# A change to a kernel

A Trainium2 kernel in Tile. Each change is traced through the code before it is run; then its result is given, and at the end why.

## The inputs

From the reference program:

~~~python
kernel_name = 'mk_adaln_ffn_d1_seqx_r2_f89b1b'
~~~

The reference program's inputs, by name, type and shape:

~~~text
x: float32 [8, 1024, 512]
cond_512: float32 [8, 256]
L0_cond_weight: float32 [512, 512]
L0_cond_bias: float32 [512]
L0_cond_affine_w: float32 [512, 256]
L0_cond_affine_b: float32 [512]
L0_ffn_router_w: float32 [64, 512]
L0_ffn_e_bias: float32 [64]
L0_ffn_gate_w: float32 [64, 512, 256]
L0_ffn_up_w: float32 [64, 512, 256]
L0_ffn_down_w: float32 [64, 256, 512]
L0_ffn_sh_gate_w: float32 [512, 1024]
L0_ffn_sh_up_w: float32 [512, 1024]
L0_ffn_sh_down_w: float32 [1024, 512]
~~~

## The kernel

This version passes the check below. Parts that the changes do not touch are left out, as marked.

~~~python
from contextlib import ExitStack
import numpy as np
import concourse.bacc as bacc
import concourse.bass as bass
import concourse.tile as tile
from concourse import mybir
from concourse._compat import with_exitstack
from concourse.bass_utils import run_bass_kernel_spmd
F32 = mybir.dt.float32
F32R = mybir.dt.float32r
I32 = mybir.dt.int32
AF = mybir.ActivationFunctionType
ALU = mybir.AluOpType
AX = mybir.AxisListType
ET = mybir.EngineType
PSUM = bass.MemoryType.PSUM
IOA = bass.IndirectOffsetOnAxis
P = 128
B, L, C = 8, 1024, 512
N = B * L
WD = 256
E, K, H, HS = 64, 8, 256, 1024
G, EPG, TG = 8, 8, 4
TT = 512
NT = N // TT
NB = N // P
KC = C // P
HC = HS // P
IT = 256
NU = N * K // IT
NI = NU + E
NSB = NI * 2
NTRASH = 2 * P
TBITS = 6
BIG = 1.0e30
C_ID, C_TRI, C_FOLD, C_CUM, C_ONE, C_IOTA = 0, 128, 256, 320, 384, 512
C_END = C_IOTA + NI
def _consts():
    c = np.zeros((P, C_END), np.float32)
    c[:, C_ID:C_ID + P] = np.eye(P)
    c[:, C_TRI:C_TRI + P] = np.triu(np.ones((P, P)), 1)
    c[:, C_FOLD:C_FOLD + E] = np.vstack([np.eye(E), np.eye(E)])
    c[:E, C_CUM:C_CUM + E] = np.triu(np.ones((E, E)))
    c[:, C_ONE:C_ONE + P] = 1.0
    c[:, C_IOTA:C_END] = np.arange(NI)[None, :]
    return c
@with_exitstack
def body(ctx, tc, xT, x, condT, wT, vecs, affT, rwT, ebias, wexp, shgu, shdn, cst, out):
    nc = tc.nc
    V, S, PE, GP, SP = nc.vector, nc.scalar, nc.tensor, nc.gpsimd, nc.sync
    def sub(o, a, b):
        V.tensor_tensor(o, a, b, ALU.subtract)
    def split(hi, lo, src):
        S.copy(hi, src)
        sub(lo, src, hi.bitcast(F32))
    y_d = nc.dram_tensor("y_d", [N + NTRASH, C], F32).ap()
    yT_d = nc.dram_tensor("yT_d", [NT, P, KC * TT], F32).ap()
    tab_d = nc.dram_tensor("tab_d", [P * NSB, 2], I32).ap()
    pp = ctx.enter_context(tc.tile_pool(name="pp", bufs=1, reuse_waits="tile"))
    cs = pp.tile([P, C_END], F32, name="cs")
    ident = cs[:, C_ID:C_ID + P]
    ones = cs[:, C_ONE:C_ONE + P]
    idr = pp.tile([P, P], F32R, name="idr")
    tokw = pp.tile([P, NSB, 2], I32, name="tokw")
    iexp = pp.tile([1, NI], I32, name="iexp")
    tbit = pp.tile([P, 8], I32, name="tbit")
    dctx = ExitStack()
    rp = dctx.enter_context(tc.tile_pool(name="rp", bufs=1, reuse_waits="tile"))
    sw = dctx.enter_context(tc.tile_pool(name="sw", bufs=1, reuse_waits="tile"))
    yp = dctx.enter_context(tc.tile_pool(name="yp", bufs=6, reuse_waits="tile"))
    hp = dctx.enter_context(tc.tile_pool(name="hp", bufs=2, reuse_waits="tile"))
    psg = dctx.enter_context(tc.tile_pool(name="psg", bufs=3, space=PSUM, reuse_waits="tile"))
    score = rp.tile([P, NB, E], F32, name="score")
    mask = rp.tile([P, E, NB], F32, name="mask")
    ebb = rp.tile([P, E], F32, name="ebb")
# ... lines 76 to 78 left out
    def gate_up(j, c):
        yh, yl = ys[j]
        pr = []
        for q in range(2):
            p_ = psg.tile([P, TT], F32, name="gu")
            n = 0
            for k in range(KC):
                for w_, y_ in ((guh[c], yh), (guh[c], yl), (gul[c], yh)):
                    PE.matmul(p_, lhsT=w_[:, q * KC + k], rhs=y_[k], start=n == 0, stop=n == 3 * KC - 1)
                    n += 1
            pr.append(p_)
        hb[j, c] = pr
    def hidden(j, c):
        pr = hb[j, c]
        h = hp.tile([P, TT], F32, name="h")
        hh = hp.tile([P, TT], F32R, name="hh")
        hl = hp.tile([P, TT], F32R, name="hl")
        S.activation(h, pr[0], AF.Silu)
        V.tensor_tensor(h, h, pr[1], ALU.mult)
        split(hh, hl, h)
        hb[j, c] = (hh, hl)
    gur = {}
    def fetch_gu(hc, stage, bufs):
        gur[hc] = stage.tile([P, 2 * KC, P], F32, name="gur", bufs=bufs)
        SP.dma_start(gur[hc], shgu[hc])
    def load_gu(hc):
        raw = gur.pop(hc)
        guh[hc] = sw_of(hc).tile([P, 2 * KC, P], F32R, name=f"guh{hc}")
        gul[hc] = sw_of(hc).tile([P, 2 * KC, P], F32R, name=f"gul{hc}")
        split(guh[hc], gul[hc], raw)
    pools = {}
    def sw_of(hc):
        return sw if hc < len(GUA) else pools["swb"]
    NBC = 8
    GUA = (1, 2, 13)
    RMA = 4
    rank0 = rp.tile([P, NBC, G, G], F32, name="rank0")
    V.memset(rank0, 0.0)
    def route_mask(c):
        bs = slice(c * NBC, (c + 1) * NBC)
        sb = rp.tile([P, NBC, E], F32, name="sb")
        e1 = rp.tile([P, NBC, E], F32, name="e1")
        V.tensor_tensor(sb, score[:, bs], ebb.unsqueeze(1).to_broadcast([P, NBC, E]), ALU.add)
        s4 = sb.rearrange("p b (g j) -> p (b g) j", j=EPG)
        e4 = e1.rearrange("p b (g j) -> p (b g) j", j=EPG)
        NG = NBC * G
        m1 = rp.tile([P, NG], F32, name="m1")
        m2 = rp.tile([P, NG], F32, name="m2")
        cn = rp.tile([P, NG], F32, name="cn")
        V.tensor_reduce(m1, s4, axis=AX.X, op=ALU.max)
        yield 1.3
        V.tensor_tensor(e4, s4, m1.unsqueeze(2).to_broadcast([P, NG, EPG]), ALU.is_equal)
        V.tensor_reduce(cn, e4, axis=AX.X, op=ALU.add)
        yield 1.3
        V.scalar_tensor_tensor(e4, e4, -BIG, s4, ALU.mult, ALU.add)
        V.tensor_reduce(m2, e4, axis=AX.X, op=ALU.max)
        yield 1.3
        V.tensor_scalar(cn, cn, 1.5, -BIG, ALU.is_lt, ALU.mult)
        V.tensor_tensor(cn, cn, m1, ALU.add)
        V.tensor_tensor(m2, m2, cn, ALU.max)
        V.tensor_tensor(m1, m1, m2, ALU.add)
        gs = m1.rearrange("p (b g) -> p b g", g=G)
        for g in range(G):
            if g:
                V.tensor_tensor(rank0[:, :, g, :g], gs[:, :, :g], gs[:, :, g:g + 1].to_broadcast([P, NBC, g]), ALU.is_ge)
            if g < G - 1:
                V.tensor_tensor(rank0[:, :, g, g + 1:], gs[:, :, g + 1:], gs[:, :, g:g + 1].to_broadcast([P, NBC, G - 1 - g]), ALU.is_gt)
            if g == 3:
                yield 0.8
        yield 0.8
        V.tensor_reduce(cn, rank0.rearrange("p b g j -> p (b g) j"), axis=AX.X, op=ALU.add)
        V.tensor_scalar(cn, cn, TG - 0.5, -BIG, ALU.is_gt, ALU.mult)
        yield 1
        V.tensor_tensor(s4, s4, cn.unsqueeze(2).to_broadcast([P, NG, EPG]), ALU.add)
        yield 0.7
        v8 = rp.tile([P, NBC, 8], F32, name="v8")
        for b in range(NBC):
            V.max(v8[:, b], sb[:, b])
            V.match_replace(e1[:, b], v8[:, b], sb[:, b], -2.0 * BIG)
            if b == NBC // 2:
                yield 1.2
        yield 1.2
        V.tensor_scalar(mask[:, :, bs].rearrange("p e b -> p b e"), e1, -1.5 * BIG, None, ALU.is_lt)
        yield 0.7
    with ExitStack() as actx:
        wa = actx.enter_context(tc.tile_pool(name="wa", bufs=1, reuse_waits="tile"))
        xa = actx.enter_context(tc.tile_pool(name="xa", bufs=2, reuse_waits="tile"))
        psa = actx.enter_context(tc.tile_pool(name="psa", bufs=1, space=PSUM, reuse_waits="tile"))
        xs, xhl, st = {}, {}, {}
        af = xa.tile([P, 2, C], F32, name="af", tag="yf")
        SP.dma_start(af, affT.rearrange("(k p) o -> p k o", p=P))
        cd = wa.tile([P, 2, B], F32, name="cd")
        S.dma_start(cd, condT.rearrange("(k p) b -> p k b", p=P))
        vc = wa.tile([P, 2, KC], F32, name="vc")
        S.dma_start(vc, vecs)
        wr = xa.tile([P, KC, C], F32, name="wr", tag="yf")
        wv = wT.rearrange("(k p) o -> k p o", p=P)
        def load_x(j):
            xs[j] = [xa.tile([P, TT], F32, name="xr", bufs=6) for _ in range(KC)]
            for k in range(KC):
                SP.dma_start(xs[j][k], xT[j, :, k * TT:(k + 1) * TT])
        xs[0] = [xa.tile([P, TT], F32, name="xr", bufs=6) for _ in range(KC)]
# ... lines 181 to 183 left out
        rr = wa.tile([P, KC, E], F32, name="rr")
# ... lines 185 to 188 left out
        ps0 = psa.tile([P, KC, B], F32, name="psm")
# ... lines 190 to 192 left out
        sty = wa.tile([P, KC, B], F32, name="sty")
        for m in range(KC):
            V.tensor_scalar(sty[:, m], ps0[:, m], 1.0 / 16.0, vc[:, 1, m:m + 1], ALU.mult, ALU.add)
        wh = wa.tile([P, KC, C], F32R, name="wh")
        wl = wa.tile([P, KC, C], F32R, name="wl")
        rhl = wa.tile([P, KC, 2, E], F32R, name="rhl")
        dc = wa.tile([P, KC, B], F32, name="dc")
        def demodulation():
            sty2 = wa.tile([P, KC, B], F32, name="sty2")
            V.tensor_tensor(sty2, sty, sty, ALU.mult)
            w2 = xa.tile([P, KC, C], F32, name="w2", tag="yt")
            for k in range(KC):
                V.tensor_tensor(w2[:, k], wr[:, k], wr[:, k], ALU.mult)
            ps1 = psa.tile([P, KC, B], F32, name="psm")
# ... lines 207 to 209 left out
            vv = wa.tile([P, KC, B], F32, name="vv")
            t0 = wa.tile([P, KC, B], F32, name="t0")
# ... lines 212 to 219 left out
        z = xa.tile([P, C], F32, name="z", tag="yt")
# ... lines 221 to 224 left out
        def split_x(j, k):
            b = j * TT // L
            if k == 0:
                xhl[j] = ([], [])
            if j == 0:
                split(wh[:, k], wl[:, k], wr[:, k])
            h = xa.tile([P, TT], F32R, name="xh", bufs=6)
            l = xa.tile([P, TT], F32R, name="xl", bufs=6)
            S.activation(h, xs[j][k], AF.Copy, scale=sty[:, k, b:b + 1])
            V.scalar_tensor_tensor(l, xs[j][k], sty[:, k, b:b + 1], h.bitcast(F32), ALU.mult, ALU.subtract)
            xhl[j][0].append(h)
            xhl[j][1].append(l)
        pys = {}
        def cond(j, m):
            hs, ls = xhl[j]
            if m == 0:
                st[j] = (xa.tile([P, KC, TT], F32, name="yf"), [], [])
            yf, yh, yl = st[j]
            yh.append(yp.tile([P, TT], F32R, name="yh"))
            yl.append(yp.tile([P, TT], F32R, name="yl"))
            py = psa.tile([P, TT], F32, name="py", bufs=3)
# ... lines 246 to 251 left out
        def cond_out(j, m):
            b = j * TT // L
            yf, yh, yl = st[j]
            py = pys.pop((j, m))
            S.activation(yf[:, m], py, AF.Identity, bias=vc[:, 0, m:m + 1], scale=dc[:, m, b:b + 1])
            V.tensor_scalar(yf[:, m], yf[:, m], 256.0, -256.0, ALU.min, ALU.max)
            S.copy(yh[m], yf[:, m])
        def cond_lo(j, m):
            yf, yh, yl = st[j]
            sub(yl[m], yf[:, m], yh[m].bitcast(F32))
            rows(j, m)
            if j < NT - 1:
                SP.dma_start(yT_d[j, :, m * TT:(m + 1) * TT], yf[:, m])
        lts = {}
        def logits(j):
            yf, yh, yl = st[j]
            plt = psa.tile([P, TT], F32, name="plt")
            n = 0
            for k in range(KC):
                for y_ in (yh, yl):
                    PE.matmul(plt, lhsT=rhl[:, k].rearrange("p a e -> p (a e)"), rhs=y_[k], start=n == 0, stop=n == 2 * KC - 1)
                    n += 1
            lts[j] = xa.tile([P, TT], F32, name="lt")
            S.copy(lts[j], plt)
        yts = {}
        def rows(j, m):
            if m == 0:
                yts[j] = xa.tile([P, TT // 32, KC, 32], F32, name="yt")
            yt = yts[j]
            V.transpose(yt[:, :, m], st[j][0][:, m].rearrange("p (t a) -> p t a", a=32))
            if m == KC - 1:
                for q in range(4):
                    SP.dma_start(
                        y_d[j * TT:(j + 1) * TT, q * P:(q + 1) * P].rearrange("(t a) c -> a t c", a=32),
                        yt[32 * q:32 * q + 32].rearrange("p t m b -> p t (m b)"),
                    )
        def scores(j):
            plg = psa.tile([P, 4, 2, E], F32, name="psm")
            for s in range(4):
                PE.transpose(plg[:, s].rearrange("p a e -> p (a e)"), lts[j][:, s * P:(s + 1) * P], ident)
            lg = xa.tile([P, 4, E], F32, name="lg")
            S.copy(lg, plg[:, :, 0])
            V.tensor_tensor(lg, lg, plg[:, :, 1], ALU.add)
            S.activation(score[:, 4 * j:4 * j + 4], lg, AF.Sigmoid)
            del st[j]
            del lts[j]
        def masks():
            for c in range(RMA):
                for cost in route_mask(c):
                    yield cost
        rgen = masks()
        with tc.manual_schedule(engines={ET.PE, ET.Activation, ET.DVE}):
            for k in range(KC):
                split_x(0, k)
            for j in range(NT):
# ... lines 307 to 311 left out
                for m in range(KC):
                    cond(j, m)
                    if j == 0 and m == 0:
                        demodulation()
                    for k in ((0,), (1,), (), (2, 3))[m] if more else ():
                        split_x(j + 1, k)
                    cond_out(j, m)
                    if j or m:
                        cond_lo(j - (m == 0), (m - 1) % KC)
                    if m == 1 and j >= 2:
                        scores(j - 2)
                    if j >= 4:
                        next(rgen, None)
                if j:
                    logits(j - 1)
# ... lines 327 to 337 left out
    with ExitStack() as bctx:
        pools["swb"] = bctx.enter_context(tc.tile_pool(name="swb", bufs=1, reuse_waits="tile"))
        xb = bctx.enter_context(tc.tile_pool(name="xb", bufs=2, reuse_waits="tile"))
        psb = bctx.enter_context(tc.tile_pool(name="psb", bufs=1, space=PSUM, reuse_waits="tile"))
        sbt = bctx.enter_context(tc.tile_pool(name="sbt", bufs=1, reuse_waits="tile"))
        dnh, dnl = {}, {}
        def fetch_dn(hc):
            gur["d", hc] = xb.tile([P, C], F32, name="dnr", tag="gur")
            SP.dma_start(gur["d", hc], shdn[hc * P:(hc + 1) * P])
        def load_dn(hc):
            raw = gur.pop(("d", hc))
            dnh[hc] = pools["swb"].tile([P, C], F32R, name=f"dnh{hc}")
            dnl[hc] = pools["swb"].tile([P, C], F32R, name=f"dnl{hc}")
            split(dnh[hc], dnl[hc], raw)
        def route_slots():
            for c in range(RMA, NB // NBC):
                for cost in route_mask(c):
                    yield cost
            rt = sbt.tile([P, E], F32, name="rt")
            for a in range(0, E, 16):
                V.tensor_reduce(rt[:, a:a + 16], mask[:, a:a + 16], axis=AX.X, op=ALU.add)
                yield 1.1
            ps = psb.tile([P, 512], F32, name="ps")
            ecnt = sbt.tile([E, 8], F32, name="ecnt")
            eci = sbt.tile([E, 1], I32, name="eci")
            PE.matmul(ps[:E, 0:1], lhsT=rt, rhs=ones[:, 0:1], start=True, stop=True)
            V.tensor_scalar(ecnt[:, 0:1], ps[:E, 0:1], float(IT - 1), None, ALU.add)
            V.tensor_copy(eci, ecnt[:, 0:1])
            V.tensor_scalar(eci, eci, 8, None, ALU.logical_shift_right)
            V.tensor_copy(ecnt[:, 1:2], eci)
            yield 1.5
            PE.matmul(ps[:E, 1:2], lhsT=cs[:E, C_CUM:C_CUM + E], rhs=ecnt[:, 1:2], start=True, stop=True)
            PE.matmul(ps[:, 2:3], lhsT=ones[:E], rhs=ecnt[:, 1:2], start=True, stop=True)
            V.tensor_copy(ecnt[:, 2:3], ps[:E, 1:2])
            ti = sbt.tile([P, 2], I32, name="ti")
            tb = sbt.tile([P, 2, 8], I32, name="tb")
            gp = sbt.tile([P, 8], F32, name="gp")
            gs = sbt.tile([P, 8], F32, name="gs")
            V.tensor_scalar(ti[:, 0:1], ps[:, 2:3], float(-NU), None, ALU.add)
            off = 0
            for b in range(TBITS - 1, -1, -1):
                V.tensor_scalar(tbit[:, b:b + 1], ti[:, 0:1], b, 1, ALU.logical_shift_right, ALU.bitwise_and)
                V.tensor_scalar(tb[:, 0, b:b + 1], ti[:, 0:1], b + 1, b + 1, ALU.logical_shift_right, ALU.logical_shift_left)
                V.tensor_scalar(tb[:, 1, b:b + 1], tb[:, 0, b:b + 1], -2.0, 2.0 * off, ALU.mult, ALU.add)
                off += 1 << b
            V.tensor_copy(gp[:, :TBITS], tb[:, 0, :TBITS])
            V.tensor_tensor(gs[:, :TBITS], tb[:, 1, :TBITS], tbit[:, :TBITS], ALU.mult)
            V.tensor_tensor(ecnt[:, 3:4], ecnt[:, 2:3], ecnt[:, 1:2], ALU.subtract)
            V.tensor_scalar(ecnt[:, 3:4], ecnt[:, 3:4], float(IT), None, ALU.mult)
            dg = sbt.tile([E, E], F32, name="dg")
            V.tensor_scalar(dg, ident[:E, :E], ecnt[:, 3:4], None, ALU.mult)
            ic = sbt.tile([E, NI], F32, name="ic")
            V.tensor_scalar(ic[:, :NU], cs[:E, C_IOTA:C_IOTA + NU], ecnt[:, 2:3], None, ALU.is_ge)
            off = NU
            for b in range(TBITS - 1, -1, -1):
                n = 1 << b
                V.tensor_scalar(ic[:, off:off + n], cs[:E, C_IOTA + NU:C_IOTA + NU + n], gp[:E, b:b + 1], ecnt[:, 2:3], ALU.add, ALU.is_ge)
                off += n
            V.memset(ic[:, off:], 0.0)
            yield 3
            PE.matmul(ps[:, 64:128], lhsT=cs[:, C_TRI:C_TRI + P], rhs=rt, start=True, stop=True)
            PE.matmul(ps[:, 128:192], lhsT=ones[:E], rhs=dg, start=True, stop=True)
            PE.matmul(ps[:1, 192:192 + NI], lhsT=ones[:E, 0:1], rhs=ic, start=True, stop=True)
            bs = sbt.tile([P, E], F32, name="bs")
            ec = sbt.tile([P, E], F32, name="ec")
            V.tensor_scalar(iexp, ps[:1, 192:192 + NI], float(E - 1), None, ALU.min)
            V.tensor_tensor_scan(ec, ones[:, 0:1].to_broadcast([P, E]), rt, 0.0, ALU.mult, ALU.add)
            V.tensor_tensor(bs, rt, ec, ALU.subtract)
            V.tensor_tensor(bs, bs, ps[:, 64:128], ALU.add)
            V.tensor_tensor(bs, bs, ps[:, 128:192], ALU.add)
            yield 1
            last = 0.0
            car = sbt.tile([P, 8], F32, name="car")
            for i, a in enumerate(range(0, E, 8)):
                sc = rp.tile([P, 8, NB], F32, name="sc", tag="sb")
                scf = sc.rearrange("p e b -> p (e b)")
                mk = mask[:, a:a + 8]
                V.tensor_tensor_scan(scf, ones[:, 0:1].to_broadcast([P, 8 * NB]), mk.rearrange("p e b -> p (e b)"), last, ALU.mult, ALU.add)
                V.tensor_copy(car[:, i:i + 1], scf[:, 8 * NB - 1:])
                last = car[:, i:i + 1]
                V.tensor_tensor(sc, sc, bs[:, a:a + 8].unsqueeze(2).to_broadcast([P, 8, NB]), ALU.add)
                V.tensor_tensor(mk, mk, sc, ALU.mult)
                yield 1.9
            twa = tokw[:, :N * K // P].rearrange("p (c b k) w -> p c b k w", b=8, k=K)
            ada = sbt.tile([P, NB // 8, 8, K], I32, name="ada")
            for c in range(NB // 8):
                bl = slice(c * 8, (c + 1) * 8)
                mv = mask[:, :, bl].rearrange("p e b -> p b e")
                p8 = sbt.tile([P, 8, 8], F32, name="p8")
                for b in range(8):
                    V.max(p8[:, b], mv[:, b])
                yield 1.1
                w8 = sbt.tile([P, 8, 8], F32, name="w8")
                for k in range(K):
                    q = rp.tile([P, 8, E], F32, name="q", tag="e1")
# ... lines 433 to 436 left out
                ws = sbt.tile([P, 8], F32, name="ws")
                V.tensor_reduce(ws, w8, axis=AX.X, op=ALU.add)
                V.tensor_scalar(ws, ws, 1.0e-20, None, ALU.add)
                V.reciprocal(ws, ws)
                tw = twa[:, c]
                V.tensor_tensor(tw[:, :, :, 1].bitcast(F32), w8, ws.unsqueeze(2).to_broadcast([P, 8, 8]), ALU.mult)
                GP.iota(tw[:, :, :, 0], pattern=[[P, 8], [0, 8]], base=c * 8 * P, channel_multiplier=1)
                V.tensor_scalar(p8, p8, -1.0, None, ALU.add)
                si = sbt.tile([P, 8, 8], I32, name="si")
                lo = sbt.tile([P, 8, 8], I32, name="lo")
                rr_ = sbt.tile([P, 8, 8], F32, name="rr_")
                r1 = sbt.tile([P, 8, 8], F32, name="r1")
                r2 = sbt.tile([P, 8, 8], F32, name="r2")
                ad = ada[:, c]
                V.tensor_copy(si, p8)
                V.tensor_scalar(lo, si, P - 1, None, ALU.bitwise_and)
                V.tensor_scalar(ad, si, 8, None, ALU.logical_shift_right)
                V.tensor_scalar(rr_, ad, float(-NU), None, ALU.add)
                for b in range(TBITS - 1, -1, -1):
                    o_ = r1 if b == TBITS - 1 else r2
                    V.tensor_scalar(o_, rr_, gp[:, b:b + 1], gs[:, b:b + 1], ALU.is_ge, ALU.mult)
                    if b < TBITS - 1:
                        V.tensor_tensor(r1, r1, r2, ALU.max)
                V.tensor_scalar(si, si, 7, None, ALU.logical_shift_right)
                V.tensor_tensor(si, si, r1, ALU.add)
                V.scalar_tensor_tensor(ad, lo, float(NSB), si, ALU.mult, ALU.add)
                yield 3.5
                for b in range(8):
                    for k in range(K):
                        i_ = GP.indirect_dma_start(tab_d, IOA(ad[:, b, k:k + 1], 0), tw[:, b, k], None)
                        i_ = getattr(i_, "ins", i_)
                        if c or b or k:
                            tc.declare_no_dep(i_, group="slots", reason="each slot is written once")
                        tc.add_to_no_dep_group("slots", i_)
                    yield 0
            GP.dma_start(tokw, tab_d.rearrange("(p s) w -> p s w", p=P))
            yield 0
        tini = tokw
        GP.iota(tini[:, :, 0].rearrange("p (s two) -> p s two", two=2), pattern=[[0, NI], [P, 2]], base=N, channel_multiplier=1)
        GP.memset(tini[:, :, 1], 0)
        SP.dma_start(tab_d.rearrange("(p s) w -> p s w", p=P), tini)
        rgen = route_slots()
        def fetch_y(j, k):
            gur["y", j, k] = xb.tile([P, TT], F32, name="yr", tag="gur")
            SP.dma_start(gur["y", j, k], yT_d[j, :, k * TT:(k + 1) * TT])
        def load_y(j, k):
            yh, yl = ys.setdefault(j, ([], []))
            yh.append(yp.tile([P, TT], F32R, name="yh"))
            yl.append(yp.tile([P, TT], F32R, name="yl"))
            split(yh[k], yl[k], gur.pop(("y", j, k)))
        po = {}
        def down(j, c):
            hh, hl = hb.pop((j, c))
            if c == 0:
                po[j] = [psb.tile([P, C], F32, name=f"po{s}") for s in range(4)]
            for s in range(4):
                ts = slice(s * P, (s + 1) * P)
                for n, (h_, w_) in enumerate(((hh, dnh), (hh, dnl), (hl, dnh))):
                    PE.matmul(po[j][s], lhsT=h_[:, ts], rhs=w_[c], start=c == 0 and n == 0, stop=c == HC - 1 and n == 2)
        xn = {}
        def fetch_res(j):
            for s in range(4):
                r = j * TT + s * P
                xn[s] = xb.tile([P, C], F32, name="xn", bufs=3)
                SP.dma_start(xn[s], x[r:r + P])
        def finish(j):
            for s in range(4):
                r = j * TT + s * P
                V.tensor_tensor(xn[s], xn[s], po[j][s], ALU.add)
                SP.dma_start(out[r:r + P], xn[s])
            del po[j]
# ... lines 508 to 511 left out
            def fetch(f, g, *a):
                f(*a)
                todo.append((g, a))
# ... lines 515 to 549 left out
    with ExitStack() as cctx:
        cp = cctx.enter_context(tc.tile_pool(name="cp", bufs=1, reuse_waits="tile"))
        psc = cctx.enter_context(tc.tile_pool(name="psc", bufs=1, space=PSUM, reuse_waits="tile"))
        def ring(n, shape, dt, name, pool=cp):
            return [pool.tile(shape, dt, name=f"{name}{q}") for q in range(n)]
        wg = {"main": ring(2, [P, 2048], F32, "wgm")}
        wd = {"main": ring(3, [P, 1024], F32, "wdm")}
        xg = {"main": ring(6, [P, C], F32R, "xgm")}
        gh, gl, xh, xl, dh, dl, hh, hl = ([] for _ in range(8))
        for q in range(3):
# ... lines 560 to 562 left out
            ):
                r_.append(cp.tile(shape, F32R, name=f"{n}{q}"))
        hf = ring(2, [P, 2, IT], F32, "hf")
        oc = ring(4, [P, C], F32, "oc")
        wg["tail"] = ring(2, [P, 2048], F32, "wgt")
        wd["tail"] = ring(3, [P, 1024], F32, "wdt")
        xg["tail"] = ring(4, [P, C], F32R, "xgt")
        pt = ring(2, [P, KC, P], F32R, "pt", psc)
        pg, pu = (ring(2, [P, 2, IT], F32, n, psc) for n in ("pg", "pu"))
        po = ring(2, [P, C], F32, "po", psc)
        held = [[None] * 2, [None] * 3]
        class Item:
            def __init__(self, i, turn, a, b):
                self.i, self.turn, self.a, self.b = i, turn, a, b
                self.t = "main" if i < NU else "tail"
                self.loaded = False
        def load(it, when=None):
            it.loaded = True
            e = SP.value_load(iexp[0:1, it.i:it.i + 1], min_val=0, max_val=E - 1)
            for a, ws in enumerate((wg[it.t], wd[it.t])):
                q = it.turn % len(ws)
                src = wexp[bass.ds(e, 1), :, 2048 * a:2048 + 1024 * a].rearrange("a p f -> p (a f)")
                c = when
                if it.t == "main":
                    c = None if held[a][q] is None else e != held[a][q]
                    held[a][q] = e
                if c is None:
                    SP.dma_start(ws[q], src)
                else:
                    SP.dma_start(ws[q], src, cond=c)
            for s in range(2):
                x_ = xg[it.t][(2 * it.turn + s) % len(xg[it.t])]
                GP.indirect_dma_start(x_.bitcast(F32), None, y_d, IOA(tokw[:, 2 * it.i + s, 0:1], 0))
        def prep(it):
            w_, h_, l_ = wg[it.t][it.turn % 2], gh[it.a], gl[it.a]
            for s in range(2):
                x_ = xg[it.t][(2 * it.turn + s) % len(xg[it.t])]
                for k in range(KC):
                    PE.transpose(pt[s][:, k], x_[:, k * P:(k + 1) * P], idr)
                sl = slice(s * P, (s + 1) * P)
                S.copy(xh[it.a][:, :, sl], pt[s].bitcast(F32))
                sub(xl[it.a][:, :, sl], pt[s].bitcast(F32), xh[it.a][:, :, sl].bitcast(F32))
            for c in range(0, 2048, 1024):
                split(h_[:, c:c + 1024], l_[:, c:c + 1024], w_[:, c:c + 1024])
        def gate_up_c(it):
            split(dh[it.b], dl[it.b], wd[it.t][it.turn % 3])
            for o, p_ in ((0, pg[it.turn % 2]), (1024, pu[it.turn % 2])):
                for m in range(2):
                    n = 0
                    for k in range(KC):
                        c = o + k * H + m * P
                        for w_, x_ in ((gh, xh), (gh, xl), (gl, xh)):
                            PE.matmul(p_[:, m], lhsT=w_[it.a][:, c:c + P], rhs=x_[it.a][:, k], start=n == 0, stop=n == 3 * KC - 1)
                            n += 1
            h = hf[it.turn % 2]
            S.activation(h, pg[it.turn % 2], AF.Silu)
            V.tensor_tensor(h, h, pu[it.turn % 2], ALU.mult)
            split(hh[it.b], hl[it.b], h)
        def down_c(it):
            prev = None
            for s in range(2):
                n = 0
                for k in range(2):
                    for h_, w_ in ((hh, dh), (hh, dl), (hl, dh)):
                        PE.matmul(po[s], lhsT=h_[it.b][:, k, s * P:(s + 1) * P], rhs=w_[it.b][:, k * C:(k + 1) * C], start=n == 0, stop=n == 5)
                        n += 1
                ob = oc[(2 * it.turn + s) % 4]
                wgt = tokw[:, 2 * it.i + s, 1:2].bitcast(F32)
                if s == 0:
                    S.mul(ob, po[s], wgt)
                else:
                    V.tensor_scalar(ob, po[s], wgt, None, ALU.mult)
                i_ = GP.indirect_dma_start(out, IOA(tokw[:, 2 * it.i + s, 0:1], 0), ob, None, compute_op=ALU.add)
                i_ = getattr(i_, "ins", i_)
                if s:
                    tc.declare_no_dep(i_, prev, reason="an item's rows differ")
                prev = i_
        def step(j, items):
            if j + 2 < len(items) and not items[j + 2].loaded:
                load(items[j + 2])
            if 0 <= j + 1 < len(items):
                prep(items[j + 1])
            if 0 <= j < len(items):
                gate_up_c(items[j])
            if j >= 1:
                down_c(items[j - 1])
        groups, i, turn = {}, NU, 0
        for b in range(TBITS - 1, -1, -1):
            j = NU - 24 * (b + 1)
            fa = [q for q in range(3) if q != (j + 1) % 3]
            fb = [q for q in range(3) if q != j % 3]
            groups[j] = (b, [Item(i + q, turn + q, fa[q % 2], fb[q % 2]) for q in range(1 << b)])
            i += 1 << b
            turn += 1 << b
        items = [Item(i, i, i % 3, i % 3) for i in range(NU)]
        with tc.manual_schedule(engines={ET.PE, ET.SP, ET.Activation, ET.DVE}):
            bits = [nc.values_load(tbit[0:1, b:b + 1], min_val=0, max_val=1) for b in range(TBITS)]
            for j in range(-2, NU + 1):
                for b, tail in [groups[j + 2]] if j + 2 in groups else []:
                    for it in tail[:2]:
                        load(it, bits[b] > 0)
                step(j, items)
                for b, tail in [groups[j]] if j in groups else []:
                    with tc.If(bits[b] > 0):
                        for q in range(-1, len(tail) + 1):
                            step(q, tail)
_SHAPES = dict(
    xT=(NT, P, KC * TT), x=(N, C), condT=(WD, B), wT=(C, C), vecs=(P, 2, KC), affT=(WD, C), rwT=(C, E),
    ebias=(1, E), wexp=(E, P, 3072), shgu=(HC, P, 2 * KC * P), shdn=(HS, C), cst=(P, C_END),
)
def _layout(i):
    f = {k: np.asarray(v) for k, v in i.items()}
    a = {}
    x2 = f["x"].reshape(N, C)
# ... lines 677 to 692 left out
def kernel(**inputs):
    arrays = _layout(inputs)
    nc = bacc.Bacc("TRN2", target_bir_lowering=False, num_devices=1)
    args = []
    for name, shape in _SHAPES.items():
        assert arrays[name].shape == shape, (name, arrays[name].shape)
        args.append(nc.dram_tensor(f"in_{name}", shape, F32, kind="ExternalInput").ap())
    out = nc.dram_tensor("out_0", (N + NTRASH, C), F32, kind="ExternalOutput").ap()
    with tile.TileContext(nc) as tc:
        body(tc, *args, out)
    r = run_bass_kernel_spmd(nc, [{f"in_{k}": v for k, v in arrays.items()}], core_ids=[0])
    return r.results[0]["out_0"][:N].reshape(B, L, C)
~~~

## The check

Each version is built for the chip and then run in the instruction-level simulator with its race detector on. The run must end, and the outputs must be finite and agree with the reference within bounds. A version can fail by a data race, a semaphore race, a deadlock, NaN or inf, wrong values, a read of memory that it has not written, or a refusal by the build. The simulator fills memory that was never written with NaN and refuses most reads of bytes that still belong to an earlier tile. Tile gives a tile its slot at its first write; tiles of one tag take their slots in the order in which the code first writes them, while other ready work may be reordered; a deadlock over slots is found when the kernel is built.

## Change 1, to the kernel above

~~~diff
--- before.py
+++ after.py
@@ -28,13 +28,17 @@
 HC = HS // P
 IT = 256
 NU = N * K // IT
-NI = NU + E
-NSB = NI * 2
+NX = E // 2
+NSB = (NU + NX) * 2
+NH = E
+NF = NU - NH // 2
+NE = NH + NF + NX
 NTRASH = 2 * P
-TBITS = 6
+TBITS = 5
+GROUPS = [(b, 1 << b) for b in range(TBITS - 1, -1, -1)] + [(TBITS, 1)]
 BIG = 1.0e30
 C_ID, C_TRI, C_FOLD, C_CUM, C_ONE, C_IOTA = 0, 128, 256, 320, 384, 512
-C_END = C_IOTA + NI
+C_END = C_IOTA + NH + NF + 16
 def _consts():
     c = np.zeros((P, C_END), np.float32)
     c[:, C_ID:C_ID + P] = np.eye(P)
@@ -42,7 +46,7 @@
     c[:, C_FOLD:C_FOLD + E] = np.vstack([np.eye(E), np.eye(E)])
     c[:E, C_CUM:C_CUM + E] = np.triu(np.ones((E, E)))
     c[:, C_ONE:C_ONE + P] = 1.0
-    c[:, C_IOTA:C_END] = np.arange(NI)[None, :]
+    c[:, C_IOTA:C_END] = np.concatenate([np.arange(NH), NH + 2 * np.arange(NF), 2 * np.arange(16)])[None, :]
     return c
 @with_exitstack
 def body(ctx, tc, xT, x, condT, wT, vecs, affT, rwT, ebias, wexp, shgu, shdn, cst, out):
@@ -62,7 +66,7 @@
     ones = cs[:, C_ONE:C_ONE + P]
     idr = pp.tile([P, P], F32R, name="idr")
     tokw = pp.tile([P, NSB, 2], I32, name="tokw")
-    iexp = pp.tile([1, NI], I32, name="iexp")
+    iexp = pp.tile([1, NE], I32, name="iexp")
     tbit = pp.tile([P, 8], I32, name="tbit")
     dctx = ExitStack()
     rp = dctx.enter_context(tc.tile_pool(name="rp", bufs=1, reuse_waits="tile"))
@@ -111,7 +115,7 @@
         return sw if hc < len(GUA) else pools["swb"]
     NBC = 8
     GUA = (1, 2, 13)
-    RMA = 4
+    RMA = 0
     rank0 = rp.tile([P, NBC, G, G], F32, name="rank0")
     V.memset(rank0, 0.0)
     def route_mask(c):
@@ -320,7 +324,7 @@
                         cond_lo(j - (m == 0), (m - 1) % KC)
                     if m == 1 and j >= 2:
                         scores(j - 2)
-                    if j >= 4:
+                    if j >= 4 and m != 2:
                         next(rgen, None)
                 if j:
                     logits(j - 1)
@@ -359,53 +363,80 @@
                 yield 1.1
             ps = psb.tile([P, 512], F32, name="ps")
             ecnt = sbt.tile([E, 8], F32, name="ecnt")
-            eci = sbt.tile([E, 1], I32, name="eci")
+            eci = sbt.tile([E, 4], I32, name="eci")
             PE.matmul(ps[:E, 0:1], lhsT=rt, rhs=ones[:, 0:1], start=True, stop=True)
-            V.tensor_scalar(ecnt[:, 0:1], ps[:E, 0:1], float(IT - 1), None, ALU.add)
-            V.tensor_copy(eci, ecnt[:, 0:1])
-            V.tensor_scalar(eci, eci, 8, None, ALU.logical_shift_right)
-            V.tensor_copy(ecnt[:, 1:2], eci)
+            V.tensor_scalar(ecnt[:, 0:1], ps[:E, 0:1], float(P - 1), None, ALU.add)
+            V.tensor_copy(eci[:, 0:1], ecnt[:, 0:1])
+            V.tensor_scalar(eci[:, 0:1], eci[:, 0:1], 7, None, ALU.logical_shift_right)
+            V.tensor_scalar(eci[:, 1:2], eci[:, 0:1], 1, None, ALU.logical_shift_right)
+            V.tensor_scalar(eci[:, 2:3], eci[:, 0:1], 1, None, ALU.bitwise_and)
+            V.tensor_copy(ecnt[:, 1:3], eci[:, 1:3])
             yield 1.5
-            PE.matmul(ps[:E, 1:2], lhsT=cs[:E, C_CUM:C_CUM + E], rhs=ecnt[:, 1:2], start=True, stop=True)
-            PE.matmul(ps[:, 2:3], lhsT=ones[:E], rhs=ecnt[:, 1:2], start=True, stop=True)
-            V.tensor_copy(ecnt[:, 2:3], ps[:E, 1:2])
-            ti = sbt.tile([P, 2], I32, name="ti")
+            PE.matmul(ps[:E, 1:3], lhsT=cs[:E, C_CUM:C_CUM + E], rhs=ecnt[:, 1:3], start=True, stop=True)
+            PE.matmul(ps[:, 3:5], lhsT=ones[:E], rhs=ecnt[:, 1:3], start=True, stop=True)
+            V.tensor_copy(ecnt[:, 3:5], ps[:E, 1:3])
+            ti = sbt.tile([P, 4], I32, name="ti")
+            tf = sbt.tile([P, 4], F32, name="tf")
             tb = sbt.tile([P, 2, 8], I32, name="tb")
             gp = sbt.tile([P, 8], F32, name="gp")
             gs = sbt.tile([P, 8], F32, name="gs")
-            V.tensor_scalar(ti[:, 0:1], ps[:, 2:3], float(-NU), None, ALU.add)
+            V.tensor_scalar(ti[:, 0:1], ps[:, 4:5], 1.0, None, ALU.add)
+            V.tensor_scalar(ti[:, 1:2], ti[:, 0:1], 1, None, ALU.logical_shift_right)
+            V.tensor_copy(tf[:, 0:1], ti[:, 1:2])
+            V.tensor_scalar(ti[:, 2:3], ps[:, 3:4], tf[:, 0:1], float(-NU), ALU.add, ALU.add)
+            V.tensor_scalar(tbit[:, TBITS:TBITS + 1], ti[:, 2:3], TBITS, None, ALU.logical_shift_right)
+            V.tensor_tensor(ti[:, 3:4], ti[:, 2:3], tbit[:, TBITS:TBITS + 1], ALU.subtract)
+            yield 1.2
             off = 0
             for b in range(TBITS - 1, -1, -1):
-                V.tensor_scalar(tbit[:, b:b + 1], ti[:, 0:1], b, 1, ALU.logical_shift_right, ALU.bitwise_and)
-                V.tensor_scalar(tb[:, 0, b:b + 1], ti[:, 0:1], b + 1, b + 1, ALU.logical_shift_right, ALU.logical_shift_left)
+                V.tensor_scalar(tbit[:, b:b + 1], ti[:, 3:4], b, 1, ALU.logical_shift_right, ALU.bitwise_and)
+                V.tensor_scalar(tb[:, 0, b:b + 1], ti[:, 3:4], b + 1, b + 1, ALU.logical_shift_right, ALU.logical_shift_left)
                 V.tensor_scalar(tb[:, 1, b:b + 1], tb[:, 0, b:b + 1], -2.0, 2.0 * off, ALU.mult, ALU.add)
                 off += 1 << b
+            yield 1.5
             V.tensor_copy(gp[:, :TBITS], tb[:, 0, :TBITS])
+            V.memset(gp[:, TBITS:TBITS + 1], float(off))
             V.tensor_tensor(gs[:, :TBITS], tb[:, 1, :TBITS], tbit[:, :TBITS], ALU.mult)
-            V.tensor_tensor(ecnt[:, 3:4], ecnt[:, 2:3], ecnt[:, 1:2], ALU.subtract)
-            V.tensor_scalar(ecnt[:, 3:4], ecnt[:, 3:4], float(IT), None, ALU.mult)
-            dg = sbt.tile([E, E], F32, name="dg")
-            V.tensor_scalar(dg, ident[:E, :E], ecnt[:, 3:4], None, ALU.mult)
-            ic = sbt.tile([E, NI], F32, name="ic")
-            V.tensor_scalar(ic[:, :NU], cs[:E, C_IOTA:C_IOTA + NU], ecnt[:, 2:3], None, ALU.is_ge)
-            off = NU
-            for b in range(TBITS - 1, -1, -1):
-                n = 1 << b
-                V.tensor_scalar(ic[:, off:off + n], cs[:E, C_IOTA + NU:C_IOTA + NU + n], gp[:E, b:b + 1], ecnt[:, 2:3], ALU.add, ALU.is_ge)
+            V.tensor_scalar(ecnt[:, 5:6], ecnt[:, 3:4], tf[:E, 0:1], 2.0, ALU.add, ALU.mult)
+            g2 = sbt.tile([E, 8], F32, name="g2")
+            ex = sbt.tile([E, NX], F32, name="ex")
+            V.tensor_scalar(g2[:, :TBITS + 1], gp[:E, :TBITS + 1], 2.0, 2.0 * NU, ALU.mult, ALU.add)
+            off = 0
+            for b, n in GROUPS:
+                V.tensor_scalar(ex[:, off:off + n], cs[:E, C_END - 16:C_END - 16 + n], g2[:, b:b + 1], None, ALU.add)
                 off += n
-            V.memset(ic[:, off:], 0.0)
-            yield 3
+            yield 1.5
+            ic = sbt.tile([E, NE], F32, name="ic")
+            for o, blk in ((0, cs[:E, C_IOTA:C_END - 16]), (NH + NF, ex)):
+                q = ic[:, o:o + blk.shape[-1]]
+                V.tensor_scalar(q, blk, ecnt[:, 4:5], None, ALU.is_ge)
+                V.scalar_tensor_tensor(q, blk, ecnt[:, 5:6], q, ALU.is_ge, ALU.add)
+            PE.matmul(ps[:1, 192:192 + NE], lhsT=ones[:E, 0:1], rhs=ic, start=True, stop=True)
+            dg = sbt.tile([E, 3, E], F32, name="dg")
+            e6 = sbt.tile([E, 4], F32, name="e6")
+            V.tensor_scalar(e6[:, 1:2], ecnt[:, 5:6], float(P), None, ALU.mult)
+            V.scalar_tensor_tensor(e6[:, 0:1], ecnt[:, 1:2], -float(IT), e6[:, 1:2], ALU.mult, ALU.add)
+            V.tensor_tensor(e6[:, 2:3], ecnt[:, 4:5], ecnt[:, 2:3], ALU.subtract)
+            V.scalar_tensor_tensor(e6[:, 2:3], e6[:, 2:3], float(P), e6[:, 1:2], ALU.mult, ALU.subtract)
+            yield 1.8
+            for q in range(3):
+                V.tensor_scalar(dg[:, q], ident[:E, :E], e6[:, q:q + 1], None, ALU.mult)
+            ie = sbt.tile([1, 2, NE], F32, name="ie")
+            V.tensor_scalar(ie[:, 0], ps[:1, 192:192 + NE], E - 0.5, -float(E), ALU.is_gt, ALU.mult)
+            V.tensor_tensor(ie[:, 1], ie[:, 0], ps[:1, 192:192 + NE], ALU.add)
+            V.tensor_scalar(iexp, ie[:, 1], float(E - 1), None, ALU.min)
             PE.matmul(ps[:, 64:128], lhsT=cs[:, C_TRI:C_TRI + P], rhs=rt, start=True, stop=True)
-            PE.matmul(ps[:, 128:192], lhsT=ones[:E], rhs=dg, start=True, stop=True)
-            PE.matmul(ps[:1, 192:192 + NI], lhsT=ones[:E, 0:1], rhs=ic, start=True, stop=True)
+            PE.matmul(ps[:, 192:192 + 3 * E], lhsT=ones[:E], rhs=dg.rearrange("p a e -> p (a e)"), start=True, stop=True)
+            yield 2.0
             bs = sbt.tile([P, E], F32, name="bs")
             ec = sbt.tile([P, E], F32, name="ec")
-            V.tensor_scalar(iexp, ps[:1, 192:192 + NI], float(E - 1), None, ALU.min)
+            odd = sbt.tile([P, 2, E], F32, name="odd")
             V.tensor_tensor_scan(ec, ones[:, 0:1].to_broadcast([P, E]), rt, 0.0, ALU.mult, ALU.add)
             V.tensor_tensor(bs, rt, ec, ALU.subtract)
             V.tensor_tensor(bs, bs, ps[:, 64:128], ALU.add)
-            V.tensor_tensor(bs, bs, ps[:, 128:192], ALU.add)
-            yield 1
+            V.tensor_tensor(bs, bs, ps[:, 192:192 + E], ALU.add)
+            V.tensor_copy(odd, ps[:, 192 + E:192 + 3 * E].rearrange("p (a e) -> p a e", e=E))
+            yield 1.3
             last = 0.0
             car = sbt.tile([P, 8], F32, name="car")
             for i, a in enumerate(range(0, E, 8)):
@@ -416,6 +447,11 @@
                 V.tensor_copy(car[:, i:i + 1], scf[:, 8 * NB - 1:])
                 last = car[:, i:i + 1]
                 V.tensor_tensor(sc, sc, bs[:, a:a + 8].unsqueeze(2).to_broadcast([P, 8, NB]), ALU.add)
+                yield 1.9
+                dd = rp.tile([P, 8, NB], F32, name="dd", tag="e1")
+                V.tensor_tensor(dd, sc, odd[:, 0, a:a + 8].unsqueeze(2).to_broadcast([P, 8, NB]), ALU.is_gt)
+                V.tensor_tensor(dd, dd, odd[:, 1, a:a + 8].unsqueeze(2).to_broadcast([P, 8, NB]), ALU.mult)
+                V.tensor_tensor(sc, sc, dd, ALU.add)
                 V.tensor_tensor(mk, mk, sc, ALU.mult)
                 yield 1.9
             twa = tokw[:, :N * K // P].rearrange("p (c b k) w -> p c b k w", b=8, k=K)
@@ -444,6 +480,7 @@
                 V.tensor_scalar(p8, p8, -1.0, None, ALU.add)
                 si = sbt.tile([P, 8, 8], I32, name="si")
                 lo = sbt.tile([P, 8, 8], I32, name="lo")
+                yield 1.7
                 rr_ = sbt.tile([P, 8, 8], F32, name="rr_")
                 r1 = sbt.tile([P, 8, 8], F32, name="r1")
                 r2 = sbt.tile([P, 8, 8], F32, name="r2")
@@ -460,7 +497,7 @@
                 V.tensor_scalar(si, si, 7, None, ALU.logical_shift_right)
                 V.tensor_tensor(si, si, r1, ALU.add)
                 V.scalar_tensor_tensor(ad, lo, float(NSB), si, ALU.mult, ALU.add)
-                yield 3.5
+                yield 1.8
                 for b in range(8):
                     for k in range(K):
                         i_ = GP.indirect_dma_start(tab_d, IOA(ad[:, b, k:k + 1], 0), tw[:, b, k], None)
@@ -472,7 +509,7 @@
             GP.dma_start(tokw, tab_d.rearrange("(p s) w -> p s w", p=P))
             yield 0
         tini = tokw
-        GP.iota(tini[:, :, 0].rearrange("p (s two) -> p s two", two=2), pattern=[[0, NI], [P, 2]], base=N, channel_multiplier=1)
+        GP.iota(tini[:, :, 0].rearrange("p (s two) -> p s two", two=2), pattern=[[0, NSB // 2], [P, 2]], base=N, channel_multiplier=1)
         GP.memset(tini[:, :, 1], 0)
         SP.dma_start(tab_d.rearrange("(p s) w -> p s w", p=P), tini)
         rgen = route_slots()
@@ -570,102 +607,143 @@
         pt = ring(2, [P, KC, P], F32R, "pt", psc)
         pg, pu = (ring(2, [P, 2, IT], F32, n, psc) for n in ("pg", "pu"))
         po = ring(2, [P, C], F32, "po", psc)
-        held = [[None] * 2, [None] * 3]
-        class Item:
-            def __init__(self, i, turn, a, b):
-                self.i, self.turn, self.a, self.b = i, turn, a, b
-                self.t = "main" if i < NU else "tail"
+        held = {}
+        class Unit:
+            def __init__(self, unit, block, nb, rings, seq, turn, a, b):
+                self.unit, self.block, self.nb, self.t = unit, block, nb, rings
+                self.seq, self.turn, self.a, self.b = seq, turn, a, b
+                self.q = seq % 2
                 self.loaded = False
-        def load(it, when=None):
-            it.loaded = True
-            e = SP.value_load(iexp[0:1, it.i:it.i + 1], min_val=0, max_val=E - 1)
-            for a, ws in enumerate((wg[it.t], wd[it.t])):
-                q = it.turn % len(ws)
+            def x(self, s):
+                r = xg[self.t]
+                return r[(2 * self.turn + s) % len(r)]
+        def load(u, when=None):
+            u.loaded = True
+            e = SP.value_load(iexp[0:1, u.unit:u.unit + 1], min_val=0, max_val=E - 1)
+            for a, ws in enumerate((wg[u.t], wd[u.t])):
+                q = u.turn % len(ws)
                 src = wexp[bass.ds(e, 1), :, 2048 * a:2048 + 1024 * a].rearrange("a p f -> p (a f)")
-                c = when
-                if it.t == "main":
-                    c = None if held[a][q] is None else e != held[a][q]
-                    held[a][q] = e
+                c, had = when, held.pop((u.t, a, q), None)
+                if when is None:
+                    c = None if had is None else e != had
+                    held[u.t, a, q] = e
                 if c is None:
                     SP.dma_start(ws[q], src)
                 else:
                     SP.dma_start(ws[q], src, cond=c)
-            for s in range(2):
-                x_ = xg[it.t][(2 * it.turn + s) % len(xg[it.t])]
-                GP.indirect_dma_start(x_.bitcast(F32), None, y_d, IOA(tokw[:, 2 * it.i + s, 0:1], 0))
-        def prep(it):
-            w_, h_, l_ = wg[it.t][it.turn % 2], gh[it.a], gl[it.a]
-            for s in range(2):
-                x_ = xg[it.t][(2 * it.turn + s) % len(xg[it.t])]
+            for s in range(u.nb):
+                GP.indirect_dma_start(u.x(s).bitcast(F32), None, y_d, IOA(tokw[:, u.block + s, 0:1], 0))
+        def prep(u):
+            w_, h_, l_ = wg[u.t][u.turn % 2], gh[u.a], gl[u.a]
+            for s in range(u.nb):
+                p_ = pt[(u.seq + s) % 2]
                 for k in range(KC):
-                    PE.transpose(pt[s][:, k], x_[:, k * P:(k + 1) * P], idr)
+                    PE.transpose(p_[:, k], u.x(s)[:, k * P:(k + 1) * P], idr)
                 sl = slice(s * P, (s + 1) * P)
-                S.copy(xh[it.a][:, :, sl], pt[s].bitcast(F32))
-                sub(xl[it.a][:, :, sl], pt[s].bitcast(F32), xh[it.a][:, :, sl].bitcast(F32))
+                S.copy(xh[u.a][:, :, sl], p_.bitcast(F32))
+                sub(xl[u.a][:, :, sl], p_.bitcast(F32), xh[u.a][:, :, sl].bitcast(F32))
             for c in range(0, 2048, 1024):
                 split(h_[:, c:c + 1024], l_[:, c:c + 1024], w_[:, c:c + 1024])
-        def gate_up_c(it):
-            split(dh[it.b], dl[it.b], wd[it.t][it.turn % 3])
-            for o, p_ in ((0, pg[it.turn % 2]), (1024, pu[it.turn % 2])):
+        def gate_up_c(u, between):
+            split(dh[u.b], dl[u.b], wd[u.t][u.turn % 3])
+            h, g_, u_ = hf[u.q], pg[u.q], pu[u.q]
+            if u.nb == 1:
+                n = 0
+                for k in range(KC):
+                    for x_, w_ in ((xh, gh), (xl, gh), (xh, gl)):
+                        wv = w_[u.a].rearrange("p (o k h) -> p k o h", o=2, k=KC)
+                        PE.matmul(g_, lhsT=x_[u.a][:, k, :P], rhs=wv[:, k], start=n == 0, stop=n == 3 * KC - 1)
+                        n += 1
+                    if k == 1:
+                        between()
+                S.activation(h[:, 0], g_[:, 0], AF.Silu)
+                V.tensor_tensor(h[:, 0], h[:, 0], g_[:, 1], ALU.mult)
+                return
+            for o, p_ in ((0, g_), (1024, u_)):
                 for m in range(2):
                     n = 0
                     for k in range(KC):
                         c = o + k * H + m * P
                         for w_, x_ in ((gh, xh), (gh, xl), (gl, xh)):
-                            PE.matmul(p_[:, m], lhsT=w_[it.a][:, c:c + P], rhs=x_[it.a][:, k], start=n == 0, stop=n == 3 * KC - 1)
+                            PE.matmul(p_[:, m], lhsT=w_[u.a][:, c:c + P], rhs=x_[u.a][:, k], start=n == 0, stop=n == 3 * KC - 1)
                             n += 1
-            h = hf[it.turn % 2]
-            S.activation(h, pg[it.turn % 2], AF.Silu)
-            V.tensor_tensor(h, h, pu[it.turn % 2], ALU.mult)
-            split(hh[it.b], hl[it.b], h)
-        def down_c(it):
+                if o == 0:
+                    between()
+            S.activation(h, g_, AF.Silu)
+            V.tensor_tensor(h, h, u_, ALU.mult)
+            split(hh[u.b], hl[u.b], h)
+        def turn_h(u):
+            h, p_ = hf[u.q], pu[u.q]
+            for m in range(2):
+                PE.transpose(p_[:, m, :P], h[:, 0, m * P:(m + 1) * P], ident)
+            split(hh[u.b][:, :, :P], hl[u.b][:, :, :P], p_[:, :, :P])
+        def down_c(u):
             prev = None
-            for s in range(2):
+            for s in range(u.nb):
+                p_ = po[(u.seq + s) % 2]
                 n = 0
                 for k in range(2):
                     for h_, w_ in ((hh, dh), (hh, dl), (hl, dh)):
-                        PE.matmul(po[s], lhsT=h_[it.b][:, k, s * P:(s + 1) * P], rhs=w_[it.b][:, k * C:(k + 1) * C], start=n == 0, stop=n == 5)
+                        PE.matmul(p_, lhsT=h_[u.b][:, k, s * P:(s + 1) * P], rhs=w_[u.b][:, k * C:(k + 1) * C], start=n == 0, stop=n == 5)
                         n += 1
-                ob = oc[(2 * it.turn + s) % 4]
-                wgt = tokw[:, 2 * it.i + s, 1:2].bitcast(F32)
+                ob = oc[(2 * u.seq + s) % 4]
+                wgt = tokw[:, u.block + s, 1:2].bitcast(F32)
                 if s == 0:
-                    S.mul(ob, po[s], wgt)
+                    S.mul(ob, p_, wgt)
                 else:
-                    V.tensor_scalar(ob, po[s], wgt, None, ALU.mult)
-                i_ = GP.indirect_dma_start(out, IOA(tokw[:, 2 * it.i + s, 0:1], 0), ob, None, compute_op=ALU.add)
+                    V.tensor_scalar(ob, p_, wgt, None, ALU.mult)
+                i_ = GP.indirect_dma_start(out, IOA(tokw[:, u.block + s, 0:1], 0), ob, None, compute_op=ALU.add)
                 i_ = getattr(i_, "ins", i_)
                 if s:
                     tc.declare_no_dep(i_, prev, reason="an item's rows differ")
                 prev = i_
-        def step(j, items):
-            if j + 2 < len(items) and not items[j + 2].loaded:
-                load(items[j + 2])
-            if 0 <= j + 1 < len(items):
-                prep(items[j + 1])
-            if 0 <= j < len(items):
-                gate_up_c(items[j])
-            if j >= 1:
-                down_c(items[j - 1])
-        groups, i, turn = {}, NU, 0
-        for b in range(TBITS - 1, -1, -1):
-            j = NU - 24 * (b + 1)
+        def step(j, units):
+            last = units[j - 1] if j >= 1 else None
+            def between():
+                if last is not None and last.nb == 1:
+                    turn_h(last)
+            if j + 2 < len(units) and not units[j + 2].loaded:
+                load(units[j + 2])
+            if 0 <= j + 1 < len(units):
+                prep(units[j + 1])
+            if 0 <= j < len(units):
+                gate_up_c(units[j], between)
+            else:
+                between()
+            if last is not None:
+                down_c(last)
+        units, nh, nf = [], 0, 0
+        for i in range(NH + NF):
+            if i % 9 in (6, 8):
+                units.append(Unit(nh, nh, 1, "tail", i, nh, i % 3, i % 3))
+                nh += 1
+            else:
+                units.append(Unit(NH + nf, NH + 2 * nf, 2, "main", i, nf, i % 3, i % 3))
+                nf += 1
+        groups, r, turn = {}, 0, 0
+        for n, (b, size) in enumerate(GROUPS):
+            j = 9 * (8 + 4 * n) + 2
             fa = [q for q in range(3) if q != (j + 1) % 3]
             fb = [q for q in range(3) if q != j % 3]
-            groups[j] = (b, [Item(i + q, turn + q, fa[q % 2], fb[q % 2]) for q in range(1 << b)])
-            i += 1 << b
-            turn += 1 << b
-        items = [Item(i, i, i % 3, i % 3) for i in range(NU)]
+            groups[j] = (b, [
+                Unit(NH + NF + r + q, 2 * (NU + r + q), 2, "tail", j + 1 + q, turn + q, fa[q % 2], fb[q % 2])
+                for q in range(size)
+            ])
+            r += size
+            turn += size
         with tc.manual_schedule(engines={ET.PE, ET.SP, ET.Activation, ET.DVE}):
-            bits = [nc.values_load(tbit[0:1, b:b + 1], min_val=0, max_val=1) for b in range(TBITS)]
-            for j in range(-2, NU + 1):
+            bits = [nc.values_load(tbit[0:1, b:b + 1], min_val=0, max_val=1) for b in range(TBITS + 1)]
+            for j in range(-2, len(units) + 1):
                 for b, tail in [groups[j + 2]] if j + 2 in groups else []:
                     for it in tail[:2]:
                         load(it, bits[b] > 0)
-                step(j, items)
+                step(j, units)
                 for b, tail in [groups[j]] if j in groups else []:
                     with tc.If(bits[b] > 0):
                         for q in range(-1, len(tail) + 1):
                             step(q, tail)
+                    for q in [q for q in held if q[0] == "tail"]:
+                        del held[q]
 _SHAPES = dict(
     xT=(NT, P, KC * TT), x=(N, C), condT=(WD, B), wT=(C, C), vecs=(P, 2, KC), affT=(WD, C), rwT=(C, E),
     ebias=(1, E), wexp=(E, P, 3072), shgu=(HC, P, 2 * KC * P), shdn=(HS, C), cst=(P, C_END),
~~~

### Trace

1. Hunks in order.
- Constants: `NSB` = 576, `NH` = 64, `NF` = 224, `NX` = 32, `NE` = 320, `TBITS` = 5; `GROUPS` sizes 16, 8, 4, 2, 1, 1; `C_END` = 816.
- `_consts`: the iota part holds block numbers 0..63, 64, 66, ..510, then 0, 2, ..30.
- `iexp` is [1, 320].
- `RMA` = 0 and `m != 2`: all masks move into `route_slots`.
- Routing: counts in blocks of 128; new `tf`, `g2`, `ex`, `e6`, `ie`, `odd`; new column ranges of `ps`.
- `dd` on tag `e1`; changed yields; iota count 288.
- Expert phase: `Unit`, one-block units on the "tail" rings, `held` as a dict, `turn_h`, new group positions.

2. Left out: the driver of `rgen` (lines 327-337, 515-549), the weight lookup (433-436), the setup of `z`, the ring shapes and `_layout`. With `RMA` = 0, `masks()` yields nothing, `next(rgen, None)` is harmless, and `range(RMA, NB // NBC)` covers chunks 0..7, so `mask` is fully written before `rt` reads it.

3. Bounds of `ps` ([P, 512], one bank). 192 + 320 = 512 fits exactly and 192 + 192 = 384 fits. Columns 1:3 hold cumulative pairs and cumulative odd flags, column 3 total pairs, column 4 total odd count O. Every matmul has start and stop set; a start clears bits and not data, so columns 64:128 survive. Row 0 of 192:512 is read into `ie` before the `dg` matmul overwrites it, a write-after-read on one tile that Tile orders. Each Vector instruction takes one PSUM tensor input.

4. Unwritten reads? `eci[:, 1:3]`, `ecnt[:, 1:6]`, `tf[:, 0:1]`, `tbit[:, :6]`, `gp[:, :6]` (column 5 by the memset), `g2[:, :6]`, `ex[:, 0:32]` and `e6[:, 0:3]` are each written before their first read. `ic` gets 0:288 and 288:320. Shifts and `bitwise_and` have I32 on both sides; pointer scalars are F32 and start at partition 0.

5. Layout. Odd blocks occupy 0..O-1, and pairs start at block 2·tf with tf = ceil(O/2) ≤ 32. Total blocks lie between 512 and 575, so `ti[:, 2:3]` = pairs + tf − 256 lies in 0..32. At 32, `tbit[5]` = 1, `ti[:, 3:4]` = 31, all five bits are set and every `gs` is 0; unit 31 lands at block 2·(256 + 31) = 574, the last group's block, and 575 < `NSB`. At 5 (binary 00101), b = 2 has prefix 0 and off 24, shift +48; b = 0 has prefix 4 and off 30, shift +52. These match r = 24 and r = 30 in `groups`.

6. Slots. `e6[1]` = 128·end, `e6[0]` = 128·end − 256·pairs, `e6[2]` = 128·(cumodd − odd) − 128·end; the order of `dg` matches the reads into `bs` and `odd`. An expert with 300 tokens has 3 blocks, 1 pair, odd = 1. One-based slots start+1..start+256 stay; start+257 exceeds `odd[0]` and moves to 128·(odd index) + 1. Values remain positive and distinct, which `V.max` and "each slot is written once" need. `dd` is 2 KiB like `e1`, and its last read precedes the next tile of that tag.

7. Expert of a block. For blk < O, the second count is 0 because end ≥ 2·tf > blk; the first count names the odd expert and is below 64. For blk ≥ O the first count is 64, which `ie` subtracts, leaving the pair owner, clipped to 63. The pad block (O odd) gets expert 0 with spare rows and weight 0. Two-block units start at block 64 ≥ 2·tf on even numbers, so both blocks share an expert and their rows differ; spare rows are N+p and N+128+p by parity. `declare_no_dep` remains true.

8. Unit list. 288 = 32·9 gives 64 one-block and 224 two-block units. Main rings: `load(j+2)` precedes `prep(j+1)`, and consecutive turns fall on different `wg` slots; `wd` has 3 slots for at most 3 live turns. One-block units 6, 8, 15, 17 have turns 0..3: `load(8)` at step 6 writes `wg` slot 1 while unit 6 was prepared at step 5, and `xg` slots alternate 0, 2.

9. Do groups and one-block units collide on the tail rings? Groups sit at j = 74, 110, 146, 182, 218, 254, all 2 mod 9. The early load happens before step 72; unit 71 last read `wg` and `xg` at step 70 and `wd` at step 71. The next one-block load is unit 78 at step 76, after the `If` behind step 74. The window is clear for every group, as the pattern has period 9.

10. Can `held` skip a needed load? The conditional load pops its slots and records nothing. For group 0, turns 0 and 1 pop both `wg` slots and `wd` slots 0, 1; `wd` slot 2 keeps an earlier one-block expert, which the slot really holds, so `e != had` inside the `If` is sound. Entries made inside the `If` go with `del held[q]`, so the next one-block loads are unconditional whichever way the branch went.

11. State across the `If`. After step 74, `prep(75)` holds a = 0 and unit 74 holds b = 2; `fa` and `fb` exclude these. Unit 74 has two blocks, its `hh` is already split, and `hf`, `pg`, `pu` carry nothing over. Tail units all have `nb` = 2, so `between` does nothing there.

12. One-block arithmetic. The old column was `o + k * H + m * P`, which equals "(o k h)" with o = 2, k = 4, h = 256. `lhsT` is [128 channels, 128 tokens], `rhs` [128, 2, 256], output 512 fp32 columns, one bank; `g_[:, 0]` is gate and `g_[:, 1]` is up. ScalarE reads the bank first and Vector follows through `h[:, 0]`, so the two engines do not meet on the bank. Only `xh[..., :P]` is read, and `prep` wrote it.

13. `turn_h`. For unit 6 (q = 0) it runs inside step 7 (q = 1), between the `pg[1]` and `pu[1]` groups, writing `pu[0]`, another bank; unit 8 pairs with unit 9 likewise. Input and `ident` are both F32. `split` reads PSUM on ScalarE, then on Vector after `hi`. It fills `hh[6 % 3]` while unit 7 fills `hh[1]`, and `down_c(6)` follows, reading `:P` only. Each wait points to earlier program order, so the manual schedule gains no cycle. The last unit, 287, has one block and is turned by the `else: between()` at j = 288.

14. Space. PSUM tiles are unchanged. `sbt` grows by 2560 (`ie`) + 512 (`dg`) + 512 (`odd`) + small tiles, near 4 KiB, while `tokw` shrinks by 512 bytes; the total cannot be formed from the printed lines. A few more expert values stay live on SP.

15. Weighing. No printed line yields a fault. Open risks are SBUF room in the second phase, register use, and the unseen driver finishing a longer `rgen`. The riskiest new access is the shared tail rings with skipped loads, closed by `j = 9 * (8 + 4 * n) + 2` and `del held[q]`. The version is expected to pass.

Verdict before the run: it passes the check (chance of passing: 72 in 100).

### Result

The version passed the check.

## Why change 1 passed

A near version read memory that it had not written, or went out of bounds:

~~~text
RuntimeError: Attempt to read data for sbuf tensor gp_4643 (id: 688) accessed memory that's potentially conflicting with
  - xl_2113 (line 236, id: 396)
~~~

From that version to this one:

~~~diff
--- before.py
+++ after.py
@@ -401,5 +401,5 @@
             g2 = sbt.tile([E, 8], F32, name="g2")
             ex = sbt.tile([E, NX], F32, name="ex")
-            V.tensor_scalar(g2, gp[:E], 2.0, 2.0 * NU, ALU.mult, ALU.add)
+            V.tensor_scalar(g2[:, :TBITS + 1], gp[:E, :TBITS + 1], 2.0, 2.0 * NU, ALU.mult, ALU.add)
             off = 0
             for b, n in GROUPS:
~~~

The narrowest margin is the tile `gp`, shape `[P, 8]`, of which only six columns are written: 0..4 by `V.tensor_copy(gp[:, :TBITS], tb[:, 0, :TBITS])` and 5 by `V.memset(gp[:, TBITS:TBITS + 1], float(off))`. The new read `V.tensor_scalar(g2[:, :TBITS + 1], gp[:E, :TBITS + 1], ...)` takes exactly columns 0..5. The later reads `g2[:, b:b + 1]` over `GROUPS` (b = 4..0, then 5) and `gp[:, b:b + 1]` (b = 4..0) stay inside that range.

The near version reads `gp[:E]`, all eight columns, so columns 6 and 7 are read unwritten. The deciding rule is the check's, seen in the message: most reads of bytes that still belong to an earlier tile are refused, and this Vector read of `gp` is one of them. The message names `gp_4643` and the earlier owner `xl_2113`, likely the `xl` tile of `split_x`, whose pool `xa` had closed before `sbt` opened. It names no instruction; the `g2` line is the only difference between the versions. The kernel before the change read `gp` one column at a time with b below `TBITS`, never past the written part.

In the near version nothing reads `g2` columns 6 and 7 afterwards, so the stale values would likely not reach the output on a chip (not run). The simulator pass settles nothing about the chip.

The trace in hindsight. Step 4 decided it, listing `gp[:, :6]` "(column 5 by the memset)" and `g2[:, :6]` as written before their first read. Step 15 ranked the shared tail rings as the riskiest access instead; the near version broke at `gp`. Step 2's "`mask` is fully written" assumed that the left-out lines make the last two `scores` calls (j = 14 and 15) and drive `rgen`, and step 14 could not form the SBUF total. The pass settles the three open doubts for this build and input: SBUF room in the second phase, register use on SP, and the driver finishing the longer `rgen`. It does not show that the count-32 case of step 5 was exercised.

To carry over. When a change adds a read of a small scratch tile allocated wider than it is filled (here `gp`, 8 columns with 6 written), list the written columns and check that the new read is sliced to them, even where the extra results go unused.
